# A change to a kernel

A Trainium2 kernel in raw Bass. Each change is traced through the code before it is run; then its result is given, and at the end why.

## The inputs

From the reference program:

~~~python
kernel_name = 'mk_sandwich_d1_jaxref_r4_6e304d'
~~~

The reference program's inputs, by name, type and shape:

~~~text
L0_attn_x: float32 [8, 1024, 256]
L0_attn_norm_w: float32 [256]
L0_attn_in_proj_w: float32 [256, 1024]
L0_attn_conv_w: float32 [512, 1, 4]
L0_attn_conv_b: float32 [512]
L0_attn_A_log: float32 [512, 16]
L0_attn_D: float32 [512]
L0_attn_x_proj_w: float32 [512, 33]
L0_attn_dt_proj_w: float32 [1, 512]
L0_attn_dt_proj_b: float32 [512]
L0_attn_out_proj_w: float32 [512, 256]
L0_ffn_gate_weight: float32 [16, 256]
L0_ffn_e_bias: float32 [16]
L0_ffn_gate_proj: float32 [16, 128, 256]
L0_ffn_up_proj: float32 [16, 128, 256]
L0_ffn_down_proj: float32 [16, 256, 128]
~~~

## The kernel

This version passes the check below. Parts that the changes do not touch are left out, as marked.

~~~python
from contextlib import ExitStack
import numpy as np
import concourse.bass as bass
from concourse import mybir
F32 = mybir.dt.float32
I32 = mybir.dt.int32
ALU = mybir.AluOpType
ACT = mybir.ActivationFunctionType
AX = mybir.AxisListType
P = 128
BATCH, SEQ, DM = 8, 1024, 256
DI, NS, TAPS = 512, 16, 4
NE, NG, DE, TOPK, TOPG = 16, 4, 128, 4, 2
CH = 256
TB = CH // P
KM = DM // P
MT = DI // P
NCH = SEQ // CH
NTILE = BATCH * MT
SG = 4
CB = P // SG
NSIG = NS // SG
NBETA = P // CB
UNITS = NSIG * NBETA
NA, NH, NTH = 2, 6, 3
SLOT = [0, 1, 2, 3, 4, 5, 0, 1, 2, 3, 0, 1, 4, 5, 2, 3]
POOL_BETAS = (1, 3)
PAIRS = NE // 2
STEPS = TB * PAIRS
TH = [n % NTH for n in range(STEPS - 1)] + [1]
HIST = TAPS - 1
assert len(SLOT) == UNITS == STEPS == len(TH)
LN_EPS, RMS_EPS = 1e-5, 1e-6
RSQRT_MAGIC = float(0x5F3759DF)
FIRST_F, FIRST_S, FIRST_Y, FIRST_P, FIRST_M, FIRST_Z = -NCH, 0, 1, NCH, NCH + 1, NCH + 2
PARTS = dict(F=FIRST_F, S=FIRST_S, Y=FIRST_Y, P=FIRST_P, M=FIRST_M, Z=FIRST_Z)
ALL = 99
PLAN = {1: dict(Y=2, F1=11), 2: dict(F1=ALL), 3: dict(Z=7), 4: dict(Z=7), 5: dict(Z=ALL, P1=2),
        6: dict(P1=7, F2=4), 7: dict(P1=7, F2=6), 8: dict(P1=8, F2=ALL), 9: dict(P1=8), 10: dict(P1=ALL),
        12: dict(F3=2), 13: dict(P2=9), 14: dict(P2=9), 15: dict(F3=ALL, P2=ALL)}
def segments():
    cuts = sorted({f for f in PARTS.values()} | {f + NTILE for f in PARTS.values()})
    out = []
    for a, b in zip(cuts, cuts[1:]):
        out.append((a, b, {p: f <= a < f + NTILE for p, f in PARTS.items()}))
    return out
def rsqrt_names(tag):
    return [f"{tag}_half", f"{tag}_guess"] + [f"{tag}_{s}{n}" for n in range(3) for s in ("a", "b", "y")]
TICK = {}
def settle(eng):
    if eng is TICK.get("engine"):
        eng.sem_inc(TICK["sem"], 1)
class Steps:
    def __init__(self, sem, names):
        self.sem, self.names, self.per, self.at = sem, names, len(names), 0
        assert len(set(names)) == len(names)
    def credit(self, eng):
        eng.sem_inc(self.sem, self.per)
    def done(self, ins, name):
        assert self.names[self.at % self.per] == name, (name, self.names[self.at % self.per])
        self.at += 1
        ins.then_inc(self.sem, 1)
    def wait(self, eng, it, name):
        eng.wait_ge(self.sem, it * self.per + (self.per + self.names.index(name) + 1))
        settle(eng)
def user_before(slots, n):
    m = n - 1
    while slots[m % len(slots)] != slots[n]:
        m -= 1
    return divmod(m, len(slots))
class Moves:
    def __init__(self, sem, n=1):
        self.sem, self.per = sem, 16 * n
    def credit(self, eng):
        eng.sem_inc(self.sem, self.per)
    def add(self, ins):
        ins.then_inc(self.sem, 16)
    def wait(self, eng, it):
        eng.wait_ge(self.sem, it * self.per + 2 * self.per)
        settle(eng)
def sandwich_kernel(nc, x, w_in, w_out, w_gu, w_dn, w_x, w_rt, cols, alog, ebias, consts, sel_dt, keep, out):
    with ExitStack() as ctx:
        def sb(name, shape, dt=F32):
            return ctx.enter_context(nc.sbuf_tensor(name, shape, dt))
        def pb(name):
            return ctx.enter_context(nc.psum_tensor(name, [P, 512], F32))
        def sem(name):
            return ctx.enter_context(nc.semaphore(name))
        def scratch(name, shape):
            return nc.dram_tensor(name, shape, F32, kind="Internal").ap()
# ... lines 91 to 97 left out
        x1_d = scratch("x1_d", (BATCH * SEQ, DM))
        def tokens(t, c):
            return t.rearrange("(c b p) h -> c p b h", b=TB, p=P)[c]
        def chunk(t, b, j):
            return t.rearrange("(b m p) (j t) -> b j p m t", m=MT, p=P, j=NCH)[b, j]
        def tile_of(t, i):
            return t.rearrange("(i p) t -> i p t", p=P)[i]
        Win = sb("Win", [P, KM, 2 * DI])
        Wout = sb("Wout", [P, MT, DM])
        Wgu = sb("Wgu", [P, KM, PAIRS, 4 * DE])
        Wdn = sb("Wdn", [P, NE, DM])
        Wx = sb("Wx", [P, MT, 2 * NS + 1])
        Wrt = sb("Wrt", [P, KM, NE])
        Cols = sb("Cols", [P, MT * (TAPS + 4) + KM])
        ADall = sb("ADall", [P, MT, UNITS + 1])
        Acur = sb("Acur", [P, UNITS])
        Ebias = sb("Ebias", [P, TB * NE])
        Cst = sb("Cst", [P, P + CB + NE * NE + NG * NG])
        SelDt = sb("SelDt", [2 * NS + 1, P])
        conv_w = Cols[:, 0:MT * TAPS].rearrange("p (m k) -> p m k", m=MT)
        conv_b, dt_w, dt_b, d_col = (Cols[:, MT * (TAPS + k):MT * (TAPS + k + 1)] for k in range(4))
        norm_w = Cols[:, MT * (TAPS + 4):MT * (TAPS + 4) + KM]
        ident = Cst[:, 0:P]
        sel_y = Cst[:, P:P + CB]
        before = Cst[:, P + CB:P + CB + NE * NE]
        before_g = Cst[:, P + CB + NE * NE:P + CB + NE * NE + NG * NG]
        fa = sb("fa", [P, 2 * TB * DM])
        xin = fa[:, 0:TB * DM].rearrange("p (b h) -> p b h", b=TB)
        xT = fa[:, TB * DM:].rearrange("p (q t) -> p q t", q=KM)
        low = fa[:, :].rearrange("p (m t) -> p m t", m=MT)
        xb = sb("xb", [P, MT, HIST + CH])
        xc = sb("xc", [P, MT, CH])
        sz = sb("sz", [P, MT, CH])
        xn = sz[:, 0:2, :]
        assert DM == CH and TB == 2
        dt = xb[:, :, HIST:HIST + CH]
# ... lines 134 to 143 left out
        dA = sb("dA", [P, NA, SEQ])
        hs = sb("hs", [P, NH, SEQ])
        yt = sb("yt", [P, SEQ])
        gt = sb("gt", [P, SEQ])
        y2 = sb("y2", [P, MT, CH])
        rn = sb("rn", [P, TB, DM])
        x1 = sb("x1", [P, TB, DM])
        x2T = sb("x2T", [P, KM, CH])
        p_st = sb("p_st", [P, TB, 6])
        p_mv = sb("p_mv", [P, TB, 2])
        p_w = sb("p_w", [P, 3, TB])
        R = rn[:, :, :].rearrange("p b h -> p (b h)")[:, 0:12 * TB * NE].rearrange("p (k e) -> p k e", k=12)
        assert MT * CH == 2 * TB * NE * NE
        RR = y2[:, :, :].rearrange("p (k m) t -> p k (m t)", k=2)
# ... lines 158 to 167 left out
        Y = [pb("Y0"), pb("Y1")]
        GU = [pb("GU0"), pb("GU1")]
        TR, MY, FB, PBK = pb("TR"), pb("MY"), pb("FB"), pb("PBK")
        f_dve = Steps(sem("f_dve"), ["bn0", "bn1", "both", "ag0", "ag1", "w1", "w2"] + rsqrt_names("r")
                      + ["xn0", "xn1", "xr0", "xr1"] + [f"c{k}{m}" for k in range(TAPS) for m in range(MT)]
                      + ["hist", "near", "lost", "dt", "dx"])
        f_pool = Steps(sem("f_pool"), ["ln"])
        f_pe = Steps(sem("f_pe"), ["tr", "ip0", "ip1", "ip2", "ip3", "xp", "db"])
        f_act = Steps(sem("f_act"), ["xT", "e0", "e1", "e2", "e3", "silu_z", "silu_x", "xd"]
                      + [f"{k}{m}" for m in range(MT) for k in ("abs", "relu")] + ["exp", "ln"])
# ... lines 178 to 183 left out
        y_dve = Steps(sem("y_dve"), ["skip0", "skip1"])
        y_pool = Steps(sem("y_pool"), ["gate"])
        route = (["sfc", "hi", "lo", "t1", "t2a", "t2b", "t2", "gs", "ggt", "geq", "gq", "ga", "gr", "gm",
                  "tmp", "gt", "eq", "eqb", "ad", "rk", "w", "ws", "we", "wr", "comb"])
        p_dve = Steps(sem("p_dve"), ["r", "bn0", "bn1", "both", "ag0", "ag1", "w1"] + rsqrt_names("r") + ["o0", "o1", "x1"]
                      + ["Bbn0", "Bbn1", "Bboth", "Bag0", "Bag1", "Bw1"] + rsqrt_names("q") + ["x20", "x21"] + route)
        p_pe = Steps(sem("p_pe"), ["op", "tr", "rt"])
        p_act = Steps(sem("p_act"), ["x2T", "sig"])
        m_in = Steps(sem("m_in"), ["x2m", "cm"])
        m_pe_g = Steps(sem("m_pe_g"), [f"g{n}" for n in range(STEPS)])
        m_pe_t = Steps(sem("m_pe_t"), [f"t{n}" for n in range(STEPS)])
        m_pe_d = Steps(sem("m_pe_d"), [f"d{n}" for n in range(STEPS)])
        m_th = Steps(sem("m_th"), [f"th{n}" for n in range(STEPS)])
        m_aT = Steps(sem("m_aT"), [f"aT{n}" for n in range(STEPS)])
        m_my = Steps(sem("m_my"), [f"my{b}" for b in range(TB)])
        m_dve = Steps(sem("m_dve"), [s for n in range(STEPS) for s in (f"a{n}", f"e{n}", f"f{n}")])
        z_dve = Steps(sem("z_dve"), ["bn0", "bn1", "both", "ag0", "ag1", "w1"] + rsqrt_names("r") + ["o0", "o1", "out"])
        ld_w = sem("ld_w")
        w_act, w_dve = sem("w_act"), sem("w_dve")
        ld_xin = Moves(sem("ld_xin"), 2)
        ld_dt = [Moves(sem(f"ld_dt{b}"), 2) for b in range(NBETA)]
        ld_bc = [Moves(sem(f"ld_bc{s}"), 2) for s in range(NSIG)]
        ld_yt, ld_y2, ld_p, ld_x1 = Moves(sem("ld_yt"), 2), Moves(sem("ld_y2")), Moves(sem("ld_p"), 2), Moves(sem("ld_x1"))
        st_xn, st_sz, st_xc, st_xd, st_dt, st_dx = (Moves(sem(f"st_{k}")) for k in ("xn", "sz", "xc", "xd", "dt", "dx"))
        st_y, st_x1, st_out = (Moves(sem(f"st_{k}")) for k in ("y", "x1", "out"))
        def of_u(beta):
            return s_up if beta in POOL_BETAS else s_u
        block = ctx.enter_context(nc.Block())
        weights = [(Win, w_in), (Cols, cols), (Cst, consts), (Wx, w_x), (SelDt, sel_dt), (Wout, w_out), (Wrt, w_rt),
                   (Ebias, ebias), (Wgu, w_gu), (Wdn, w_dn)]
        @block.sync
        def _(sp):
            TICK.update(engine=sp, sem=sem("sp_tick"))
            for m in (ld_xin, *ld_dt, *ld_bc, ld_yt, ld_y2, ld_p, ld_x1,
                      st_xn, st_sz, st_xc, st_xd, st_dt, st_dx, st_y, st_x1, st_out):
                m.credit(sp)
            sp.dma_start(ADall[:, :, :], alog).then_inc(ld_w, 16)
            for t, src in weights:
                full = t[tuple(slice(None) for _ in src.shape)]
                sp.dma_start(full, src).then_inc(ld_w, 16)
            def load_tile(i, betas=range(NBETA)):
                for beta in betas:
                    rows = slice(beta * CB, (beta + 1) * CB)
                    s_act.wait(sp, i - 1, f"dA{UNITS - NBETA + beta}")
                    ld_dt[beta].add(sp.dma_start(dtr[:, beta, :], tile_of(dt_d, i)[rows, :].partition_broadcast(SG)))
                    of_u(beta).wait(sp, i - 1, f"u{UNITS - NBETA + beta}")
                    ld_dt[beta].add(sp.dma_start(dxr[:, beta, :], tile_of(dx_d, i)[rows, :].partition_broadcast(SG)))
            def load_bc(b, sigmas=range(NSIG)):
                last = b * NCH - 1
                for s in sigmas:
                    end = (s + 1) * NBETA - 1
                    for k, t in enumerate((Bb, Cb)):
                        if k == 0:
                            for steps in (s_u, s_up):
                                steps.wait(sp, last, [u for u in steps.names if int(u[1:]) <= end][-1])
                        else:
                            s_hc.wait(sp, last, f"c{end}")
                        src = bc_d.rearrange("(b k s g) t -> b k s g t", b=BATCH, k=2, g=SG)[b, k, s]
                        ld_bc[s].add(sp.dma_start(t[:, s, :], src.unsqueeze(1).broadcast_to([SG, CB, SEQ])))
            def body(b, j, on, fetch, ends_row):
                i = b * NCH + j
                cf, cp, cz = i - FIRST_F, i - FIRST_P, i - FIRST_Z
                if on["F"]:
                    f_dve.wait(sp, cf - 1, "dt")
                    ld_xin.add(sp.dma_start(xin[:, :, :], tokens(x, cf)))
                    ld_xin.add(sp.dma_start(kp[:, :], keep[j]))
                if on["P"]:
                    p_dve.wait(sp, cp - 1, "comb")
                    st_x1.wait(sp, cp - 1)
                    ld_p.add(sp.dma_start(rn[:, :, :], tokens(xn_d, cp)))
                    ld_p.add(sp.dma_start(x1[:, :, :], tokens(x, cp)))
                if on["Z"]:
                    st_out.wait(sp, cz - 1)
                    st_x1.wait(sp, cz)
                    ld_x1.add(sp.dma_start(x1m[:, :, :], tokens(x1_d, cz)))
                if on["Y"]:
                    y_pool.wait(sp, i - FIRST_Y, "gate")
                    st_y.add(sp.dma_start(tile_of(y_d, i - FIRST_Y), yt[:, :]))
                if on["P"]:
                    if on["Y"]:
                        st_y.wait(sp, i - FIRST_Y)
                    p_dve.wait(sp, cp - 1, "comb")
                    ld_y2.add(sp.dma_start(y2[:, :, :], chunk(y_d, b - 1, j)))
                if on["S"]:
# ... lines 268 to 271 left out
                if on["F"]:
                    f_dve.wait(sp, cf, "xn1")
                    st_xn.add(sp.dma_start(tokens(xn_d, cf), xn[:, :, :]))
                if on["Z"]:
                    z_dve.wait(sp, cz, "out")
                    st_out.add(sp.dma_start(tokens(out, cz), x1m[:, :, :]))
                if on["F"]:
                    f_act.wait(sp, cf, "silu_z")
                    st_sz.add(sp.dma_start(chunk(sz_d, b + 1, j), sz[:, :, :]))
                    f_act.wait(sp, cf, "silu_x")
                    st_xc.add(sp.dma_start(chunk(xc_d, b + 1, j), xc[:, :, :]))
                if on["P"]:
                    p_dve.wait(sp, cp, "x1")
                    st_x1.add(sp.dma_start(tokens(x1_d, cp), x1[:, :, :]))
                if on["F"]:
                    f_act.wait(sp, cf, "xd")
                    st_xd.add(sp.dma_start(
                        bc_d.rearrange("(b r) (j t) -> b j r t", b=BATCH, j=NCH)[b + 1, j], xd[0:2 * NS, :]))
                    if fetch and ends_row:
                        st_xd.wait(sp, cf)
# ... lines 292 to 294 left out
                if on["F"]:
                    f_dve.wait(sp, cf, "dt")
                    st_dt.add(sp.dma_start(chunk(dt_d, b + 1, j), dt))
                    f_dve.wait(sp, cf, "dx")
                    st_dx.add(sp.dma_start(chunk(dx_d, b + 1, j), xc[:, :, :]))
                if fetch and ends_row:
# ... lines 301 to 306 left out
            def whole(b, j0, j1, on):
                if j1 == NCH:
                    j1 -= 1
                    if j1 > j0:
                        whole(b, j0, j1, on)
                    body(b, j1, on, -1 < b < BATCH - 1, True)
                elif j1 - j0 == 1:
                    body(b, j0, on, -1 < b < BATCH, False)
                else:
                    with sp.Fori(j0, j1) as j:
                        body(b, j, on, -1 < b < BATCH, False)
            parts_at = lambda i: next(on for a, e, on in segments() if a <= i < e)
            segs = segments()
            def row(b):
                j = 0
                while j < NCH:
                    i = b * NCH + j
                    seg = next(((a, e, on) for a, e, on in segs if a <= i < e), None)
                    if seg is None:
                        return
                    a, e, on = seg
                    j1 = min(NCH, e - b * NCH)
                    whole(b, j, j1, on)
                    j = j1
            row(-1)
            for st in (st_sz, st_xc, st_xd, st_dt, st_dx):
                st.wait(sp, NCH - 1)
            load_bc(0)
            load_tile(0)
            row(0)
            row(1)
# ... lines 338 to 343 left out
            row(BATCH)
            row(BATCH + 1)
            for st, n in ((st_xn, NTILE), (st_y, NTILE), (st_x1, NTILE), (st_out, NTILE)):
                st.wait(sp, n - 1)
        def run(eng, body):
            for a, e, on in segments():
                if e - a == 1:
                    body(a, on)
                else:
                    with eng.Fori(a - FIRST_F, e - FIRST_F) as k:
                        body(k, on, FIRST_F)
        @block.tensor
        def _(pe):
            for s in (f_pe, s_pe, p_pe, m_pe_g, m_pe_t, m_pe_d):
                s.credit(pe)
            pe.wait_ge(ld_w, 16 * (len(weights) + 1))
            pe.wait_ge(w_dve, 1)
            def body(k, on, base=0):
                i = k + base
                cf, cp, cm_, cz = i - FIRST_F, i - FIRST_P, i - FIRST_M, i - FIRST_Z
                def gate_up(n):
                    if n == 0:
                        m_in.wait(pe, cm_, "x2m")
                    g = GU[n % 2]
                    m_dve.wait(pe, cm_ if n >= 2 else cm_ - 1, f"f{(n - 2) % STEPS}")
                    b, p = divmod(n, PAIRS)
                    for q in range(KM):
                        mm = pe.matmul(g[:, :], x2m[:, q, b * P:(b + 1) * P], Wgu[:, q, p, :],
                                       start=(q == 0), stop=(q == KM - 1))
                    m_pe_g.done(mm, f"g{n}")
                def turn(c, n):
                    m_dve.wait(pe, c, f"f{n}")
                    m_aT.wait(pe, c if n >= 1 else c - 1, f"aT{(n - 1) % STEPS}")
                    for e in range(2):
                        mm = pe.transpose(TR[:, e * DE:(e + 1) * DE], th[:, TH[n], e * DE:(e + 1) * DE], ident)
                    m_pe_t.done(mm, f"t{n}")
                def down(c, n):
                    b, p = divmod(n, PAIRS)
                    m_aT.wait(pe, c, f"aT{n}")
                    if p == 0:
                        m_my.wait(pe, c if b else c - 1, f"my{(b - 1) % TB}")
                    for e in range(2):
                        mm = pe.matmul(MY[:, b * DM:(b + 1) * DM], aT[:, n % 2, e * DE:(e + 1) * DE],
                                       Wdn[:, 2 * p + e, :], start=(p == 0 and e == 0),
                                       stop=(p == PAIRS - 1 and e == 1))
                    m_pe_d.done(mm, f"d{n}")
                def add_states(tile, s):
                    if s == 0:
                        y_dve.wait(pe, tile - 1, "skip1")
                    s_hc.wait(pe, tile, f"c{(s + 1) * NBETA - 1}")
                    for h in range(2):
                        for beta in range(NBETA):
                            mm = pe.matmul(Y[h][beta * CB:(beta + 1) * CB, :], sel_y,
                                           hs[:, SLOT[s * NBETA + beta], h * 512:(h + 1) * 512],
                                           start=(s == 0), stop=(s == NSIG - 1), tile_position=(0, beta * CB))
                    s_pe.done(mm, f"y{s}")
                def f_turn():
                    f_dve.wait(pe, cf, "xr1")
                    f_act.wait(pe, cf - 1, f"relu{MT - 1}")
                    for q in range(KM):
                        for b in range(TB):
                            mm = pe.transpose(FB[:, q * CH + b * P:q * CH + (b + 1) * P],
                                              xin[:, b, q * P:(q + 1) * P], ident)
                    f_pe.done(mm, "tr")
                def f_in(r):
                    f_act.wait(pe, cf, "xT" if r == 0 else f"e{r - 1}")
                    for m in range(2):
                        for q in range(KM):
                            c0 = (2 * r + m) * P
                            mm = pe.matmul(FB[:, m * CH:(m + 1) * CH], Win[:, q, c0:c0 + P], xT[:, q, :],
                                           start=(q == 0), stop=(q == KM - 1))
                    f_pe.done(mm, f"ip{r}")
                def f_x():
                    f_act.wait(pe, cf, "silu_x")
                    for m in range(MT):
                        mm = pe.matmul(FB[0:2 * NS + 1, 0:CH], Wx[:, m, :], xc[:, m, :],
                                       start=(m == 0), stop=(m == MT - 1))
                    f_pe.done(mm, "xp")
                def f_dt():
                    f_act.wait(pe, cf, "xd")
                    f_pe.done(pe.matmul(FB[:, CH:2 * CH], SelDt[:, :], xd[:, :], start=True, stop=True), "db")
                def p_out():
                    ld_y2.wait(pe, cp)
                    p_act.wait(pe, cp - 1, "sig")
                    for b in range(TB):
                        for m in range(MT):
                            mm = pe.matmul(PBK[:, b * DM:(b + 1) * DM], y2[:, m, b * P:(b + 1) * P], Wout[:, m, :],
                                           start=(m == 0), stop=(m == MT - 1))
                    p_pe.done(mm, "op")
                def p_turn():
                    p_dve.wait(pe, cp, "x21")
                    for q in range(KM):
                        for b in range(TB):
                            mm = pe.transpose(PBK[:, q * CH + b * P:q * CH + (b + 1) * P],
                                              rn[:, b, q * P:(q + 1) * P], ident)
                    p_pe.done(mm, "tr")
                def p_route():
                    p_act.wait(pe, cp, "x2T")
                    for b in range(TB):
                        for q in range(KM):
                            mm = pe.matmul(PBK[:, b * NE:(b + 1) * NE], x2T[:, q, b * P:(b + 1) * P], Wrt[:, q, :],
                                           start=(q == 0), stop=(q == KM - 1))
                    p_pe.done(mm, "rt")
                at = {}
                if on["F"]:
                    at.update({(3, "F"): [f_turn], (4, "F"): [lambda: f_in(0)], (5, "F"): [lambda: f_in(1)],
                               (6, "F"): [lambda: f_in(2)], (7, "F"): [lambda: f_in(3)],
                               (10, "F"): [f_x], (11, "F"): [f_dt]})
                if on["P"]:
                    at.update({(5, "P"): [p_out], (11, "P"): [p_turn], (12, "P"): [p_route]})
                for n in range(STEPS):
                    if on["M"]:
                        gate_up(n)
                    for f in at.get((n, "F"), []) + at.get((n, "P"), []):
                        f()
                    for lag, step in ((2, turn), (3, down)):
                        if on["M"] and n >= lag:
                            step(cm_, n - lag)
                        if on["Z"] and n < lag:
                            step(cz, n - lag + STEPS)
                    if on["Y"] and n == 0:
                        add_states(i - FIRST_Y, NSIG - 1)
                    if on["S"] and n and n % NBETA == 0:
                        add_states(i, n // NBETA - 1)
            run(pe, body)
        @block.scalar
        def _(act):
            for s in (f_act, s_act, p_act, m_in, m_th, m_aT, m_my):
                s.credit(act)
            act.wait_ge(ld_w, 16 * (len(weights) + 1))
            act.activation(ADall[:, :, 0:UNITS], ADall[:, :, 0:UNITS], ACT.Exp).then_inc(w_act, 1)
            act.wait_ge(w_dve, 2)
            def body(k, on, base=0):
                i = k + base
                cf, cp, cm_, cz = i - FIRST_F, i - FIRST_P, i - FIRST_M, i - FIRST_Z
                def decay(n):
                    beta = n % NBETA
                    if n == 0:
                        s_act.wait(act, i - 1, f"dA{UNITS - 1}")
                        s_act.done(act.activation(Acur[:, :], ADall[:, i % MT, 0:UNITS], ACT.Copy), "ad")
                        s_act.wait(act, i, "ad")
                    if n < NBETA:
                        ld_dt[beta].wait(act, i)
                    s_sc.wait(act, i if n >= NA else i - 1, f"h{(n - NA) % UNITS}")
                    s_act.done(act.activation(dA[:, n % NA, :], dtr[:, beta, :], ACT.Exp, scale=Acur[:, n:n + 1]),
                               f"dA{n}")
                def tanh(n):
                    m_pe_g.wait(act, cm_, f"g{n}")
                    back, m = user_before(TH, n)
                    m_pe_t.wait(act, cm_ + back, f"t{m}")
                    m_th.done(act.activation(th[:, TH[n], :], GU[n % 2][:, 0:2 * DE], ACT.Tanh, scale=0.5), f"th{n}")
                def evac(c, n):
                    m_pe_t.wait(act, c, f"t{n}")
                    m_pe_d.wait(act, c if n >= 2 else c - 1, f"d{(n - 2) % STEPS}")
                    m_aT.done(act.activation(aT[:, n % 2, :], TR[:, 0:2 * DE], ACT.Copy), f"aT{n}")
                def evac_y(c, b):
                    m_pe_d.wait(act, c, f"d{(b + 1) * PAIRS - 1}")
                    z_dve.wait(act, c - 1, "o1")
                    m_my.done(act.activation(my[:, b, :], MY[:, b * DM:(b + 1) * DM], ACT.Copy), f"my{b}")
                def f_xT():
                    f_pe.wait(act, cf, "tr")
                    f_pe.wait(act, cf - 1, "ip3")
                    f_act.done(act.activation(xT[:, :, :], FB[:, :].rearrange("p (q t) -> p q t", q=KM), ACT.Copy), "xT")
                def f_ev(r):
                    f_pe.wait(act, cf, f"ip{r}")
                    src = FB[:, :].rearrange("p (m t) -> p m t", m=2)
                    if r < 2:
                        if r == 0:
                            f_dve.wait(act, cf - 1, "dx")
                            st_dt.wait(act, cf - 1)
                        dst = xb[:, 2 * r:2 * r + 2, HIST:HIST + CH]
                    else:
                        if r == 2:
                            st_xn.wait(act, cf)
                        dst = sz[:, 2 * r - 4:2 * r - 2, :]
                    f_act.done(act.activation(dst, src, ACT.Copy), f"e{r}")
                def f_silu():
                    f_act.wait(act, cf, "e3")
                    f_act.done(act.activation(sz[:, :, :], sz[:, :, :], ACT.Silu), "silu_z")
                    f_dve.wait(act, cf, f"c3{MT - 1}")
                    f_act.done(act.activation(xc[:, :, :], xc[:, :, :], ACT.Silu), "silu_x")
                def f_xd():
                    f_pe.wait(act, cf, "xp")
                    st_xd.wait(act, cf - 1)
                    f_act.done(act.activation(xd[:, :], FB[0:2 * NS + 1, 0:CH], ACT.Copy), "xd")
                def f_sp():
                    f_pe.wait(act, cf, "db")
                    st_sz.wait(act, cf)
                    f_dve.wait(act, cf, "hist")
                    for m in range(MT):
                        wb = dict(scale=dt_w[:, m:m + 1], bias=dt_b[:, m:m + 1])
                        f_act.done(act.activation(sz[:, m, :], FB[:, CH:2 * CH], ACT.Abs, **wb), f"abs{m}")
                        f_act.done(act.activation(dt[:, m, :], FB[:, CH:2 * CH], ACT.Relu, **wb), f"relu{m}")
                    f_act.wait(act, cf, f"abs{MT - 1}")
                    f_act.done(act.activation(sz[:, :, :], sz[:, :, :], ACT.Exp, scale=-1.0), "exp")
                def f_ln():
                    f_dve.wait(act, cf, "lost")
                    f_act.done(act.activation(sz[:, :, :], sz[:, :, :], ACT.Ln, bias=1.0), "ln")
                def p_x2T():
                    p_pe.wait(act, cp, "tr")
                    m_in.wait(act, cp - 1, "x2m")
                    p_act.done(act.activation(x2T[:, :, :], PBK[:, :].rearrange("p (q t) -> p q t", q=KM), ACT.Copy), "x2T")
                def p_sig():
                    p_pe.wait(act, cp, "rt")
                    p_dve.wait(act, cp - 1, "comb")
                    p_act.done(act.activation(R[:, 0, :], PBK[:, 0:TB * NE], ACT.Sigmoid), "sig")
                def take_x():
                    m_pe_g.wait(act, cm_ - 1, f"g{STEPS - 1}")
                    p_act.wait(act, cm_, "x2T")
                    m_in.done(act.activation(x2m[:, :, :], x2T[:, :, :], ACT.Copy), "x2m")
                def take_c():
                    m_dve.wait(act, cm_ - 1, f"f{STEPS - 1}")
                    p_dve.wait(act, cm_, "comb")
                    m_in.done(act.activation(cm[:, :], comb[:, :], ACT.Copy), "cm")
                for n in range(STEPS):
# ... lines 559 to 573 left out
                    if on["Z"]:
                        if n < 2:
                            evac(cz, n - 2 + STEPS)
                        if n == 2:
                            evac_y(cz, 1)
                    if on["F"]:
                        if n == 3:
                            f_xT()
                        if 4 <= n < 8:
                            f_ev(n - 4)
                        if n == 9:
                            f_silu()
                        if n == 10:
                            f_xd()
                        if n == 11:
                            f_sp()
                        if n == 13:
                            f_ln()
                    if on["P"]:
                        if n == 11:
                            p_x2T()
                        if n == 12:
                            p_sig()
            run(act, body)
        @block.gpsimd
        def _(pool):
            for s in (s_up, s_hc, y_pool, f_pool):
                s.credit(pool)
            def body(k, on, base=0):
                i = k + base
                cf = i - FIRST_F
                def inputs(n):
                    s, beta = divmod(n, NBETA)
                    if s == 0:
                        ld_dt[beta].wait(pool, i)
                    ld_bc[s].wait(pool, i // NCH)
                    back, m = user_before(SLOT, n)
                    s_pe.wait(pool, i + back, f"y{m // NBETA}")
                    s_up.done(pool.tensor_tensor(hs[:, SLOT[n], :], dxr[:, beta, :], Bb[:, s, :], ALU.mult), f"u{n}")
                for n in range(UNITS):
                    if on["S"]:
                        for m in range(0 if n == 0 else n + 2, min(n + 3, UNITS)):
                            if m % NBETA in POOL_BETAS:
                                inputs(m)
                    if on["F"] and n == 14:
                        f_act.wait(pool, cf, "ln")
                        f_pool.done(pool.tensor_tensor(low, low, sz[:, :, :], ALU.add), "ln")
                    if on["Y"] and n == 2:
                        y_dve.wait(pool, i - FIRST_Y, "skip1")
                        y_pool.done(pool.tensor_tensor(yt[:, :], yt[:, :], gt[:, :], ALU.mult), "gate")
                    if on["S"]:
                        s_sc.wait(pool, i, f"h{n}")
                        if n % NBETA == 0:
                            ld_bc[n // NBETA].wait(pool, i // NCH)
                        h = hs[:, SLOT[n], :]
                        s_hc.done(pool.tensor_tensor(h, h, Cb[:, n // NBETA, :], ALU.mult), f"c{n}")
            run(pool, body)
        @block.vector
        def _(dve):
            for s in (f_dve, s_u, s_sc, y_dve, p_dve, m_dve, z_dve):
                s.credit(dve)
            dve.wait_ge(ld_w, 16 * (len(weights) + 1))
            for q in range(KM):
                ins = dve.tensor_scalar(Win[:, q, :], Win[:, q, :], norm_w[:, q:q + 1], None, ALU.mult)
            ins.then_inc(w_dve, 1)
            dve.wait_ge(w_act, 1)
            dve.tensor_scalar(ADall[:, :, 0:UNITS], ADall[:, :, 0:UNITS], -1.0, None, ALU.mult).then_inc(w_dve, 1)
            dve.memset(xb[:, :, :], 0.0).then_inc(w_dve, 1)
            dve.wait_ge(w_dve, 3)
            def body(k, on, base=0):
                i = k + base
                cf, cp, cm_, cz, iy = i - FIRST_F, i - FIRST_P, i - FIRST_M, i - FIRST_Z, i - FIRST_Y
                def op(steps, it, name, emit, *after):
                    for a in after[-1:]:
                        steps.wait(dve, it, a)
                    steps.done(emit(), name)
                def rsqrt(steps, it, tag, w, after):
# ... lines 651 to 658 left out
                    for n in range(3):
# ... lines 660 to 667 left out
                        yield
                def stats(steps, it, pre, src, st, mv, after):
                    for b in range(TB):
                        op(steps, it, f"{pre}bn{b}", lambda: dve.bn_stats(st[:, b, :], src[:, b, :]), *after)
                        yield
                    op(steps, it, f"{pre}both", lambda: dve.memset(mark[:, :], 0.0), f"{pre}bn1")
                    for b in range(TB):
                        op(steps, it, f"{pre}ag{b}", lambda: dve.bn_aggr(mv[:, b, :], st[:, b, :]))
                        yield
# ... lines 677 to 695 left out
                def part_f2():
                    st_dx.wait(dve, cf - 1)
                    f_act.wait(dve, cf, "e1")
                    for t in range(TAPS):
                        for m in range(MT):
# ... lines 701 to 708 left out
                            yield
                    op(f_dve, cf, "hist", lambda: dve.tensor_scalar(
                        xb[:, :, 0:HIST], xb[:, :, CH:CH + HIST], kp[:, 0:1], None, ALU.mult))
                    yield
                def part_f3():
                    f_act.wait(dve, cf, "exp")
                    op(f_dve, cf, "near", lambda: dve.tensor_scalar(low, sz[:, :, :], 1.0, -1.0, ALU.add, ALU.add))
                    yield
                    op(f_dve, cf, "lost", lambda: dve.tensor_tensor(low, sz[:, :, :], low, ALU.subtract), "near")
                    yield
                    f_pool.wait(dve, cf, "ln")
                    op(f_dve, cf, "dt", lambda: dve.tensor_tensor(dt, dt, low, ALU.add))
                    yield
                    st_xc.wait(dve, cf)
                    f_pe.wait(dve, cf, "xp")
                    op(f_dve, cf, "dx", lambda: dve.tensor_tensor(xc[:, :, :], dt, xc[:, :, :], ALU.mult), "dt")
                    yield
                def inputs(n):
                    s, beta = divmod(n, NBETA)
                    if s == 0:
                        ld_dt[beta].wait(dve, i)
                    if beta == 0:
                        ld_bc[s].wait(dve, i // NCH)
                    back, m = user_before(SLOT, n)
                    s_pe.wait(dve, i + back, f"y{m // NBETA}")
                    s_u.done(dve.tensor_tensor(hs[:, SLOT[n], :], dxr[:, beta, :], Bb[:, s, :], ALU.mult), f"u{n}")
                def scan(n):
                    s_act.wait(dve, i, f"dA{n}")
                    of_u(n % NBETA).wait(dve, i, f"u{n}")
                    s_sc.done(dve.tensor_tensor_scan(hs[:, SLOT[n], :], dA[:, n % NA, :], hs[:, SLOT[n], :], 0.0,
                                                     ALU.mult, ALU.add), f"h{n}")
                def part_y():
                    s_pe.wait(dve, iy, f"y{NSIG - 1}")
                    ld_yt.wait(dve, iy)
                    for h in range(2):
                        op(y_dve, iy, f"skip{h}", lambda: dve.scalar_tensor_tensor(
                            out=yt[:, h * 512:(h + 1) * 512], in0=yt[:, h * 512:(h + 1) * 512],
                            scalar=ADall[:, iy % MT, UNITS:UNITS + 1], in1=Y[h][:, :], op0=ALU.mult, op1=ALU.add))
                        yield
                def part_p():
                    p_pe.wait(dve, cp, "op")
                    ld_p.wait(dve, cp)
                    op(p_dve, cp, "r", lambda: dve.tensor_tensor(
                        rn[:, :, :], PBK[:, :].rearrange("p (b h) -> p b h", b=TB), rn[:, :, :], ALU.add))
                    yield
                    yield from stats(p_dve, cp, "", rn, p_st, p_mv, ("r",))
                    op(p_dve, cp, "w1", lambda: dve.tensor_scalar(p_w[:, 0, :], p_mv[:, :, 1], LN_EPS, None, ALU.add), "ag1")
                    yield
                    yield from rsqrt(p_dve, cp, "r", p_w, "w1")
                    for b in range(TB):
                        op(p_dve, cp, f"o{b}", lambda: dve.tensor_scalar(
                            rn[:, b, :], rn[:, b, :], p_mv[:, b, 0:1], p_w[:, 1, b:b + 1], ALU.subtract, ALU.mult), "r_y2")
                        yield
                    op(p_dve, cp, "x1", lambda: dve.tensor_tensor(x1[:, :, :], rn[:, :, :], x1[:, :, :], ALU.add), "o1")
                    yield
                    yield from stats(p_dve, cp, "B", x1, p_st, p_mv, ("x1",))
                    op(p_dve, cp, "Bw1", lambda: dve.tensor_scalar(p_w[:, 0, :], p_mv[:, :, 1], LN_EPS, None, ALU.add), "Bag1")
                    yield
                    yield from rsqrt(p_dve, cp, "q", p_w, "Bw1")
                    for b in range(TB):
                        op(p_dve, cp, f"x2{b}", lambda: dve.tensor_scalar(
                            rn[:, b, :], x1[:, b, :], p_mv[:, b, 0:1], p_w[:, 1, b:b + 1], ALU.subtract, ALU.mult), "q_y2")
                        yield
                def part_p2():
                    p_act.wait(dve, cp, "sig")
                    G = TB * NG
                    score, sfc, tmp, w = (R[:, k, :] for k in (0, 1, 2, 3))
# ... lines 776 to 867 left out
                def big(n):
                    if on["S"]:
                        for m in range(0 if n == 0 else n + 1, min(n + 2, UNITS)):
                            if m % NBETA not in POOL_BETAS:
                                inputs(m)
                                yield
                        scan(n)
                        yield
                    if on["M"]:
                        yield from expert(n)
# ... lines 878 to 887 left out
def kernel(**inputs):
# ... lines 889 to 896 left out
    alog = g["attn_A_log"].reshape(MT, NBETA, CB, NSIG, SG).transpose(4, 2, 0, 3, 1).reshape(P, MT, UNITS)
# ... lines 898 to 900 left out
    before = (i_[None, :] < i_[:, None]).astype(np.float32).reshape(1, -1)
    before_g = (j_[None, :] < j_[:, None]).astype(np.float32).reshape(1, -1)
    sel_dt = np.zeros((2 * NS + 1, P), np.float32)
# ... lines 904 to 906 left out
    arrays = dict(
        x=np.ascontiguousarray(g["attn_x"].reshape(BATCH * SEQ, DM)),
        w_in=tiles(g["attn_in_proj_w"]),
        w_out=tiles(g["attn_out_proj_w"]),
        w_gu=tiles(np.concatenate([gate, up], axis=2)),
        w_dn=np.ascontiguousarray(g["ffn_down_proj"].transpose(2, 0, 1)),
        w_x=tiles(g["attn_x_proj_w"][:, order]),
        w_rt=tiles(np.ascontiguousarray(g["ffn_gate_weight"].T)),
        cols=np.concatenate([conv, col(g["attn_conv_b"]), col(g["attn_dt_proj_w"]), col(g["attn_dt_proj_b"]),
                             col(g["attn_D"]), tiles(g["attn_norm_w"].reshape(DM, 1))[:, :, 0]], axis=1),
        alog=np.concatenate([alog, col(g["attn_D"])[:, :, None]], axis=2),
        ebias=np.broadcast_to(np.tile(g["ffn_e_bias"], TB), (P, TB * NE)),
        consts=np.concatenate([eye, np.tile(np.eye(CB, dtype=np.float32), (SG, 1)),
                               np.broadcast_to(before, (P, NE * NE)), np.broadcast_to(before_g, (P, NG * NG))], axis=1),
        sel_dt=sel_dt,
# ... lines 922 to 925 left out
    for name, a in arrays.items():
        a = np.ascontiguousarray(a)
        feed[f"in_{name}"] = a
        args.append(nc.dram_tensor(f"in_{name}", a.shape, mybir.dt.from_np(a.dtype), kind="ExternalInput").ap())
    o = nc.dram_tensor("out_0", (BATCH * SEQ, DM), F32, kind="ExternalOutput").ap()
# ... lines 931 to 934 left out
~~~

## The check

Each version is built for the chip and then run in the instruction-level simulator with its race detector on. The run must end, and the outputs must be finite and agree with the reference within bounds. A version can fail by a data race, a semaphore race, a deadlock, NaN or inf, wrong values, a read of memory that it has not written, or a refusal by the build. The simulator fills memory that was never written with NaN and refuses most reads of bytes that still belong to an earlier tile. The race detector takes semaphore waits and drains, with what follows from them, as order. Queue order serves between TensorE's matmuls and transposes, except in the row-tile case below; on another engine it does not order a compute instruction's write after an earlier compute instruction's read, whatever the distance. It also counts as data races, when nothing orders them, two engines on one PSUM bank and 32-partition quadrant, reads included; two matmuls from different row tiles of one tiling mode into one bank and quadrant; and two Pool instructions in which different Q7 cores both read or both write the same 16 partitions, the cores being counted from each operand's start partition. A wait on an engine's compute instruction covers its earlier compute instructions. Most reads of SBUF or PSUM bytes last written under another tensor's name are refused, padding included.

## Change 1, to the kernel above

~~~diff
--- before.py
+++ after.py
@@ -35,9 +35,9 @@
 FIRST_F, FIRST_S, FIRST_Y, FIRST_P, FIRST_M, FIRST_Z = -NCH, 0, 1, NCH, NCH + 1, NCH + 2
 PARTS = dict(F=FIRST_F, S=FIRST_S, Y=FIRST_Y, P=FIRST_P, M=FIRST_M, Z=FIRST_Z)
 ALL = 99
-PLAN = {1: dict(Y=2, F1=11), 2: dict(F1=ALL), 3: dict(Z=7), 4: dict(Z=7), 5: dict(Z=ALL, P1=2),
-        6: dict(P1=7, F2=4), 7: dict(P1=7, F2=6), 8: dict(P1=8, F2=ALL), 9: dict(P1=8), 10: dict(P1=ALL),
-        12: dict(F3=2), 13: dict(P2=9), 14: dict(P2=9), 15: dict(F3=ALL, P2=ALL)}
+PLAN = {0: dict(F1=9), 1: dict(Y=2, F1=ALL), 3: dict(Z=7), 4: dict(Z=7), 5: dict(Z=ALL, F2=4),
+        6: dict(F2=7), 7: dict(P1=7, F2=ALL), 8: dict(P1=10), 9: dict(P1=10), 10: dict(P1=ALL),
+        11: dict(F3=2), 13: dict(P2=9), 14: dict(P2=9, F3=ALL), 15: dict(P2=ALL)}
 def segments():
     cuts = sorted({f for f in PARTS.values()} | {f + NTILE for f in PARTS.values()})
     out = []
@@ -121,10 +121,10 @@
         sel_y = Cst[:, P:P + CB]
         before = Cst[:, P + CB:P + CB + NE * NE]
         before_g = Cst[:, P + CB + NE * NE:P + CB + NE * NE + NG * NG]
-        fa = sb("fa", [P, 2 * TB * DM])
-        xin = fa[:, 0:TB * DM].rearrange("p (b h) -> p b h", b=TB)
-        xT = fa[:, TB * DM:].rearrange("p (q t) -> p q t", q=KM)
-        low = fa[:, :].rearrange("p (m t) -> p m t", m=MT)
+        xin = sb("xin", [P, TB, DM])
+        fx = sb("fx", [P, 2 * TB * DM])
+        xT = fx[:, TB * DM:].rearrange("p (q t) -> p q t", q=KM)
+        low = fx[:, :].rearrange("p (m t) -> p m t", m=MT)
         xb = sb("xb", [P, MT, HIST + CH])
         xc = sb("xc", [P, MT, CH])
         sz = sb("sz", [P, MT, CH])
@@ -147,7 +147,7 @@
         gt = sb("gt", [P, SEQ])
         y2 = sb("y2", [P, MT, CH])
         rn = sb("rn", [P, TB, DM])
-        x1 = sb("x1", [P, TB, DM])
+        x1 = fx[:, 0:TB * DM].rearrange("p (b h) -> p b h", b=TB)
         x2T = sb("x2T", [P, KM, CH])
         p_st = sb("p_st", [P, TB, 6])
         p_mv = sb("p_mv", [P, TB, 2])
@@ -187,7 +187,7 @@
                   "tmp", "gt", "eq", "eqb", "ad", "rk", "w", "ws", "we", "wr", "comb"])
         p_dve = Steps(sem("p_dve"), ["r", "bn0", "bn1", "both", "ag0", "ag1", "w1"] + rsqrt_names("r") + ["o0", "o1", "x1"]
                       + ["Bbn0", "Bbn1", "Bboth", "Bag0", "Bag1", "Bw1"] + rsqrt_names("q") + ["x20", "x21"] + route)
-        p_pe = Steps(sem("p_pe"), ["op", "tr", "rt"])
+        p_pe = Steps(sem("p_pe"), ["op0", "op1", "tr", "rt"])
         p_act = Steps(sem("p_act"), ["x2T", "sig"])
         m_in = Steps(sem("m_in"), ["x2m", "cm"])
         m_pe_g = Steps(sem("m_pe_g"), [f"g{n}" for n in range(STEPS)])
@@ -198,7 +198,7 @@
         m_my = Steps(sem("m_my"), [f"my{b}" for b in range(TB)])
         m_dve = Steps(sem("m_dve"), [s for n in range(STEPS) for s in (f"a{n}", f"e{n}", f"f{n}")])
         z_dve = Steps(sem("z_dve"), ["bn0", "bn1", "both", "ag0", "ag1", "w1"] + rsqrt_names("r") + ["o0", "o1", "out"])
-        ld_w = sem("ld_w")
+        ld_w, ld_w2 = sem("ld_w"), sem("ld_w2")
         w_act, w_dve = sem("w_act"), sem("w_dve")
         ld_xin = Moves(sem("ld_xin"), 2)
         ld_dt = [Moves(sem(f"ld_dt{b}"), 2) for b in range(NBETA)]
@@ -209,18 +209,18 @@
         def of_u(beta):
             return s_up if beta in POOL_BETAS else s_u
         block = ctx.enter_context(nc.Block())
-        weights = [(Win, w_in), (Cols, cols), (Cst, consts), (Wx, w_x), (SelDt, sel_dt), (Wout, w_out), (Wrt, w_rt),
-                   (Ebias, ebias), (Wgu, w_gu), (Wdn, w_dn)]
+        early = [(ADall, alog), (Cst, consts), (Cols, cols), (Win, w_in), (Wx, w_x), (SelDt, sel_dt)]
+        late = [(Wout, w_out), (Wrt, w_rt), (Ebias, ebias), (Wgu, w_gu), (Wdn, w_dn)]
         @block.sync
         def _(sp):
             TICK.update(engine=sp, sem=sem("sp_tick"))
             for m in (ld_xin, *ld_dt, *ld_bc, ld_yt, ld_y2, ld_p, ld_x1,
                       st_xn, st_sz, st_xc, st_xd, st_dt, st_dx, st_y, st_x1, st_out):
                 m.credit(sp)
-            sp.dma_start(ADall[:, :, :], alog).then_inc(ld_w, 16)
-            for t, src in weights:
-                full = t[tuple(slice(None) for _ in src.shape)]
-                sp.dma_start(full, src).then_inc(ld_w, 16)
+            def load_weights(lot, done):
+                for t, src in lot:
+                    sp.dma_start(t[tuple(slice(None) for _ in src.shape)], src).then_inc(done, 16)
+            load_weights(early, ld_w)
             def load_tile(i, betas=range(NBETA)):
                 for beta in betas:
                     rows = slice(beta * CB, (beta + 1) * CB)
@@ -244,14 +244,16 @@
                 i = b * NCH + j
                 cf, cp, cz = i - FIRST_F, i - FIRST_P, i - FIRST_Z
                 if on["F"]:
-                    f_dve.wait(sp, cf - 1, "dt")
+                    f_pe.wait(sp, cf - 1, "tr")
                     ld_xin.add(sp.dma_start(xin[:, :, :], tokens(x, cf)))
+                    f_dve.wait(sp, cf - 1, "hist")
                     ld_xin.add(sp.dma_start(kp[:, :], keep[j]))
                 if on["P"]:
                     p_dve.wait(sp, cp - 1, "comb")
                     st_x1.wait(sp, cp - 1)
+                    f_dve.wait(sp, cf - 1 if on["F"] else NTILE - 1, "dt")
                     ld_p.add(sp.dma_start(rn[:, :, :], tokens(xn_d, cp)))
-                    ld_p.add(sp.dma_start(x1[:, :, :], tokens(x, cp)))
+                    ld_p.add(sp.dma_start(x1, tokens(x, cp)))
                 if on["Z"]:
                     st_out.wait(sp, cz - 1)
                     st_x1.wait(sp, cz)
@@ -282,7 +284,7 @@
                     st_xc.add(sp.dma_start(chunk(xc_d, b + 1, j), xc[:, :, :]))
                 if on["P"]:
                     p_dve.wait(sp, cp, "x1")
-                    st_x1.add(sp.dma_start(tokens(x1_d, cp), x1[:, :, :]))
+                    st_x1.add(sp.dma_start(tokens(x1_d, cp), x1))
                 if on["F"]:
                     f_act.wait(sp, cf, "xd")
                     st_xd.add(sp.dma_start(
@@ -328,7 +330,11 @@
                     j1 = min(NCH, e - b * NCH)
                     whole(b, j, j1, on)
                     j = j1
-            row(-1)
+            lead_in = parts_at(-NCH)
+            body(-1, 0, lead_in, False, False)
+            load_weights(late, ld_w2)
+            with sp.Fori(1, NCH) as j:
+                body(-1, j, lead_in, False, False)
             for st in (st_sz, st_xc, st_xd, st_dt, st_dx):
                 st.wait(sp, NCH - 1)
             load_bc(0)
@@ -347,6 +353,8 @@
                 st.wait(sp, n - 1)
         def run(eng, body):
             for a, e, on in segments():
+                if a == FIRST_P:
+                    eng.wait_ge(ld_w2, 16 * len(late))
                 if e - a == 1:
                     body(a, on)
                 else:
@@ -356,7 +364,7 @@
         def _(pe):
             for s in (f_pe, s_pe, p_pe, m_pe_g, m_pe_t, m_pe_d):
                 s.credit(pe)
-            pe.wait_ge(ld_w, 16 * (len(weights) + 1))
+            pe.wait_ge(ld_w, 16 * len(early))
             pe.wait_ge(w_dve, 1)
             def body(k, on, base=0):
                 i = k + base
@@ -422,14 +430,14 @@
                 def f_dt():
                     f_act.wait(pe, cf, "xd")
                     f_pe.done(pe.matmul(FB[:, CH:2 * CH], SelDt[:, :], xd[:, :], start=True, stop=True), "db")
-                def p_out():
-                    ld_y2.wait(pe, cp)
-                    p_act.wait(pe, cp - 1, "sig")
-                    for b in range(TB):
-                        for m in range(MT):
-                            mm = pe.matmul(PBK[:, b * DM:(b + 1) * DM], y2[:, m, b * P:(b + 1) * P], Wout[:, m, :],
-                                           start=(m == 0), stop=(m == MT - 1))
-                    p_pe.done(mm, "op")
+                def p_out(b):
+                    if b == 0:
+                        ld_y2.wait(pe, cp)
+                        p_act.wait(pe, cp - 1, "sig")
+                    for m in range(MT):
+                        mm = pe.matmul(PBK[:, b * DM:(b + 1) * DM], y2[:, m, b * P:(b + 1) * P], Wout[:, m, :],
+                                       start=(m == 0), stop=(m == MT - 1))
+                    p_pe.done(mm, f"op{b}")
                 def p_turn():
                     p_dve.wait(pe, cp, "x21")
                     for q in range(KM):
@@ -446,16 +454,14 @@
                     p_pe.done(mm, "rt")
                 at = {}
                 if on["F"]:
-                    at.update({(3, "F"): [f_turn], (4, "F"): [lambda: f_in(0)], (5, "F"): [lambda: f_in(1)],
-                               (6, "F"): [lambda: f_in(2)], (7, "F"): [lambda: f_in(3)],
-                               (10, "F"): [f_x], (11, "F"): [f_dt]})
+                    at.update({2: [f_turn], 3: [lambda: f_in(0)], 4: [lambda: f_in(1)], 5: [lambda: f_in(2)],
+                               6: [lambda: f_in(3)], 9: [f_x], 10: [f_dt]})
                 if on["P"]:
-                    at.update({(5, "P"): [p_out], (11, "P"): [p_turn], (12, "P"): [p_route]})
+                    for n, f in ((5, lambda: p_out(0)), (6, lambda: p_out(1)), (11, p_turn), (12, p_route)):
+                        at[n] = at.get(n, []) + [f]
                 for n in range(STEPS):
                     if on["M"]:
                         gate_up(n)
-                    for f in at.get((n, "F"), []) + at.get((n, "P"), []):
-                        f()
                     for lag, step in ((2, turn), (3, down)):
                         if on["M"] and n >= lag:
                             step(cm_, n - lag)
@@ -465,12 +471,14 @@
                         add_states(i - FIRST_Y, NSIG - 1)
                     if on["S"] and n and n % NBETA == 0:
                         add_states(i, n // NBETA - 1)
+                    for f in at.get(n, []):
+                        f()
             run(pe, body)
         @block.scalar
         def _(act):
             for s in (f_act, s_act, p_act, m_in, m_th, m_aT, m_my):
                 s.credit(act)
-            act.wait_ge(ld_w, 16 * (len(weights) + 1))
+            act.wait_ge(ld_w, 16 * len(early))
             act.activation(ADall[:, :, 0:UNITS], ADall[:, :, 0:UNITS], ACT.Exp).then_inc(w_act, 1)
             act.wait_ge(w_dve, 2)
             def body(k, on, base=0):
@@ -503,7 +511,7 @@
                 def f_xT():
                     f_pe.wait(act, cf, "tr")
                     f_pe.wait(act, cf - 1, "ip3")
-                    f_act.done(act.activation(xT[:, :, :], FB[:, :].rearrange("p (q t) -> p q t", q=KM), ACT.Copy), "xT")
+                    f_act.done(act.activation(xT, FB[:, :].rearrange("p (q t) -> p q t", q=KM), ACT.Copy), "xT")
                 def f_ev(r):
                     f_pe.wait(act, cf, f"ip{r}")
                     src = FB[:, :].rearrange("p (m t) -> p m t", m=2)
@@ -577,17 +585,17 @@
                         if n == 2:
                             evac_y(cz, 1)
                     if on["F"]:
-                        if n == 3:
+                        if n == 2:
                             f_xT()
-                        if 4 <= n < 8:
-                            f_ev(n - 4)
+                        if 3 <= n < 7:
+                            f_ev(n - 3)
+                        if n == 8:
+                            f_silu()
                         if n == 9:
-                            f_silu()
+                            f_xd()
                         if n == 10:
-                            f_xd()
-                        if n == 11:
                             f_sp()
-                        if n == 13:
+                        if n == 12:
                             f_ln()
                     if on["P"]:
                         if n == 11:
@@ -615,7 +623,7 @@
                         for m in range(0 if n == 0 else n + 2, min(n + 3, UNITS)):
                             if m % NBETA in POOL_BETAS:
                                 inputs(m)
-                    if on["F"] and n == 14:
+                    if on["F"] and n == 13:
                         f_act.wait(pool, cf, "ln")
                         f_pool.done(pool.tensor_tensor(low, low, sz[:, :, :], ALU.add), "ln")
                     if on["Y"] and n == 2:
@@ -632,7 +640,7 @@
         def _(dve):
             for s in (f_dve, s_u, s_sc, y_dve, p_dve, m_dve, z_dve):
                 s.credit(dve)
-            dve.wait_ge(ld_w, 16 * (len(weights) + 1))
+            dve.wait_ge(ld_w, 16 * len(early))
             for q in range(KM):
                 ins = dve.tensor_scalar(Win[:, q, :], Win[:, q, :], norm_w[:, q:q + 1], None, ALU.mult)
             ins.then_inc(w_dve, 1)
@@ -712,6 +720,9 @@
                     yield
                 def part_f3():
                     f_act.wait(dve, cf, "exp")
+                    if on["P"]:
+                        st_x1.wait(dve, cp)
+                        p_dve.wait(dve, cp, "x21")
                     op(f_dve, cf, "near", lambda: dve.tensor_scalar(low, sz[:, :, :], 1.0, -1.0, ALU.add, ALU.add))
                     yield
                     op(f_dve, cf, "lost", lambda: dve.tensor_tensor(low, sz[:, :, :], low, ALU.subtract), "near")
@@ -746,7 +757,7 @@
                             scalar=ADall[:, iy % MT, UNITS:UNITS + 1], in1=Y[h][:, :], op0=ALU.mult, op1=ALU.add))
                         yield
                 def part_p():
-                    p_pe.wait(dve, cp, "op")
+                    p_pe.wait(dve, cp, f"op{TB - 1}")
                     ld_p.wait(dve, cp)
                     op(p_dve, cp, "r", lambda: dve.tensor_tensor(
                         rn[:, :, :], PBK[:, :].rearrange("p (b h) -> p b h", b=TB), rn[:, :, :], ALU.add))
@@ -759,7 +770,7 @@
                         op(p_dve, cp, f"o{b}", lambda: dve.tensor_scalar(
                             rn[:, b, :], rn[:, b, :], p_mv[:, b, 0:1], p_w[:, 1, b:b + 1], ALU.subtract, ALU.mult), "r_y2")
                         yield
-                    op(p_dve, cp, "x1", lambda: dve.tensor_tensor(x1[:, :, :], rn[:, :, :], x1[:, :, :], ALU.add), "o1")
+                    op(p_dve, cp, "x1", lambda: dve.tensor_tensor(x1, rn[:, :, :], x1, ALU.add), "o1")
                     yield
                     yield from stats(p_dve, cp, "B", x1, p_st, p_mv, ("x1",))
                     op(p_dve, cp, "Bw1", lambda: dve.tensor_scalar(p_w[:, 0, :], p_mv[:, :, 1], LN_EPS, None, ALU.add), "Bag1")
~~~

### Trace

**Step 1. Inventory, in diff order.**
- PLAN: DVE pieces move. F1 goes to slots 0-1, F2 to 5-7, P1 to 7-10, F3 to 11 and 14.
- `fa` becomes `xin` (own tensor) plus `fx`. `xT` and `low` lie in `fx`, and `x1` becomes the first half of `fx`.
- `p_pe` names: `op` becomes `op0`, `op1`.
- New semaphore `ld_w2`; weights split into `early` (6) and `late` (5).
- SP body: the xin load waits on `f_pe` tr, the kp load on hist, and the x1 load also on dt.
- `row(-1)` becomes one body, the late loads, then `Fori(1, NCH)`.
- `run` waits on `ld_w2` at `FIRST_P`.
- PE: `p_out(b)` is split, F work comes one slot earlier, and F/P work is placed after turn, down and add_states.
- ACT F work and the Pool `ln` come one slot earlier.
- DVE: `near` gains two waits when P is on; `r` waits on `op1`.

Partly left out and not judged: body, expert, kernel, part_f, part_f2, part_p2, part_z, rsqrt, shuffle.

**Step 2. Space and operand forms.** Before: `fa` 4096 B and `x1` 2048 B per partition. After: `xin` 2048 B and `fx` 4096 B. The total is unchanged. `x1` is now an AP and is used as `x1`, `x1[:, b, :]` and `src[:, b, :]`, the forms `low` and the old `xin` view already take. `xin` is a tensor indexed with three subscripts in the printed uses. All accesses to the shared bytes go under the name `fx`.

**Step 3. Weights.** `load_weights(early, ld_w)` gives 6 × 16 = 96, and PE, ACT and DVE wait for `16 * len(early)` = 96. The lead-in reads Win, Wx, SelDt, Cols, Cst and ADall, all early. Wout, Wrt and Ebias belong to P (first i = 4), Wgu and Wdn to M (first i = 5). The segment cuts are -4, 0, 1, 4, 5, 6, 28, 32, 33, 36, 37, 38, so `if a == FIRST_P` fires at 4 on every engine that calls `run`, with 5 × 16 = 80. That is the full count, the only value that the Trainium skill's DMA page accepts as landed. Nobody reads late weights sooner.

**Step 4. Lead-in on SP.** `body(-1, 0, ...)` has cf = 0, then the loop runs j = 1, 2, 3 with cf = j. Together that is cf 0..3, as before. The earlier call passed `ends_row=True` at j = 3 but fetch False, and the visible tests are `fetch and ends_row`. The late DMAs are issued after `f_dve.wait(sp, 0, "dx")`, which needs early weights only. No cycle forms.

**Step 5. Does the earlier xin load overwrite live data?** Load cf waits `f_pe.wait(sp, cf - 1, "tr")`. The transposes read xin, and `f_turn` waited `xr1`, which covers DVE's statistics and in-place writes. For cf = 0 the wait is met by the credit. kp is read by hist, and its load waits for hist of cf-1. Could increments of two trips mix on `ld_xin`? The xin load cf+1 needs tr of cf, hence DVE past `ld_xin` of cf with both DMAs landed. The counts stay separate.

**Step 6. What did the removed wait on dt protect?** The old chain put all of trip cf after dt of cf-1.
- `xT`: ACT writes it at cf over bytes that DVE's dt of cf-1 read as `low`. `f_xT` waits tr of cf, which follows xr1 of cf on DVE; that count lies beyond dt of cf-1 and covers it.
- `sz` through `xn`: Pool's `ln` and DVE's near and lost read it at cf-1. DVE passed `f_pool.wait(dve, cf, "ln")` before dt, and that Pool step followed ACT's ln, which waited for lost. The next F1 on DVE comes later still.
- The `st_sz` read: `f_sp` waits `st_sz` before `exp`, which DVE awaited.
- FB: `f_turn` keeps its own wait on relu.
- xb: `f_ev(0)` keeps dx and st_dt.

Each leftover hazard has its own line.

**Step 7. x1 against low, both directions.** Middle trip i = 10: cf = 14, cp = 6.
- The x1 load waits dt of cf 13. dt is the last reader of `low`, after Pool's write. It also waits comb and st_x1 of cp 5.
- `near` at cf 14 overwrites x1 of cp 6. Readers: the x1 op, the B statistics and x20/x21 on DVE, and the store DMA. `p_dve.wait(dve, cp, "x21")` and `st_x1.wait(dve, cp)` cover them.
- Same-queue order would not serve a write after a read, but the x21 wait is an explicit one.

First overlap i = 4: cf-1 = 7, cp = 0. Last i = 27: cf = 31, cp = 23. At i = 28 F is off, and the load waits dt of `NTILE - 1` = 31, the final one. From 28 to 35 no new `low` write exists. Printed part_p does not read x1 after x21.

**Step 8. xT against x1 and low.** x1 occupies columns 0..511 and xT 512..1023, so they are disjoint. `near` covers xT as well; PE's ip3 read precedes db, abs and exp, which `near` awaits. Ordered.

**Step 9. Can the new waits hang?** `near` runs in DVE slot 11, and P1 is ALL at slot 10, so x21 is already issued. The x1 store on SP stands after gate (Pool 2), xn1 (DVE 1), out (DVE 5), silu_z and silu_x (ACT 8, from DVE 7). All come before slot 11.

**Step 10. The rest of the pipeline by slot.**
- xr1 DVE 1; tr PE 2; xT ACT 2; ip0 PE 3; e0 ACT 3; e1 ACT 4; F2 DVE 5.
- e2 ACT 5 needs st_xn, which SP issues after xn1. ip3 PE 6, e3 ACT 6.
- c33 DVE 7; silu ACT 8; xp PE 9; xd ACT 9; db PE 10; exp ACT 10; near and lost DVE 11; ln ACT 12; Pool 13; dt DVE 14.

Every F stage has moved one slot earlier together. PE at slot 2 does turn(0) and the Z down(15) before f_turn, while ACT does the evacuations before f_xT, so both orders agree. DVE slot 0 waits `ld_xin` of cf, the first DMA pair of SP's body i; SP gets there needing only trip i-1 results.

Pool at 13 first does inputs(15): SLOT 3, earlier user 9, so it waits y2. PE issues y2 at slot 12, now before p_route. No loop there.

**Step 11. The split p_out.** PBK columns 0..255 are finished by op0 at slot 5, and op1 at slot 6 starts with `start=(m == 0)`. By the Trainium skill's PSUM page this clears the bank's bits, not its data, and group 0 has no further accumulation. The only next reader, `r`, waits `op1`, so no engine reads the bank between. The old PBK reader is covered by sig of cp-1. The other printed `p_pe` waits use tr and rt, which remain.

**Step 12. Weighing.** No printed line leaves a hazard open. The riskiest new access is `near` writing over x1 in `fx` while its store may be in flight. `st_x1.wait(dve, cp)` closes it, and the reverse direction is closed by SP's dt wait. What remains is the hidden part of part_f and the generator scheduling. The forecast is that the version passes.

Verdict before the run: it passes the check (chance of passing: 88 in 100).

### Result

The version passed the check.

## Why change 1 passed

A near version failed with a data race:

~~~text
RaceCondition: Single-core race (core 0)
WRITE(fx) without proper synchronization with prior op READ(fx) which is DVE instruction #547, but this WRITE is only synchronized with DVE instructions through #546.
Prior Instruction I-7063 : DVE TensorScalarPtr wait:S[p_dve]>=103 out=[dt.float32@rn_set:[[512, 128], [1, 256]]] in=[dt.float32@fx_set:[[1024, 128], [1, 256]], dt.float32@p_mv_set:[[4, 128], [1, 1]], dt.float32@p_w_set+2:[[6, 128], [1, 1]]] op0=AluOpType.subtract reverse0=False op1=AluOpType.mult reverse1=False apply_transpose=False is_tensor_scalar_addr=False is_scalar_tensor_tensor=False is_tensor_tensor_scan=False negate_second_output=False  update:S[p_dve]++1
[cut]
~~~

From that version to this one:

~~~diff
--- before.py
+++ after.py
@@ -723,4 +723,5 @@
                     if on["P"]:
                         st_x1.wait(dve, cp)
+                        p_dve.wait(dve, cp, "x21")
                     op(f_dve, cf, "near", lambda: dve.tensor_scalar(low, sz[:, :, :], 1.0, -1.0, ALU.add, ALU.add))
                     yield
~~~

`x1` is now the first half of `fx`, and `low` covers all of `fx`, so `near` writes over bytes that part P has just read. The place most easily broken is the last of those reads.

The near version had `st_x1.wait(dve, cp)` but not `p_dve.wait(dve, cp, "x21")`. The store behind `st_x1` waits only for `x1`, so it says nothing about the later reads by `x20` and `x21`. The message names a DVE read of `fx` with output `rn_set` at offset 0 and `p_w_set+2`. That is `x20`, with b = 0. Its `wait:S[p_dve]>=103` is 65 + 38, the `q_y2` wait of cp = 0, so it belongs to the first P trip. The write was synchronized only through #546, and the read is #547. The message does not print the writer; it is likely `near`, the instruction that the added line precedes.

The added line waits for `x21`, and by the check's rule a wait on an engine's compute instruction covers its earlier compute instructions, so `x20` is covered too. The deciding rule is also the check's: on an engine other than TensorE, queue order does not order a compute instruction's write after an earlier compute instruction's read. In the other direction, SP's wait on "dt" before the `x1` load keeps the load behind the last use of `low`. The simulator pass settles nothing about the chip.

The trace in hindsight. The forecast was right. Step 7 decided it: it names both waits before `near` and says that queue order would not serve a write after a read. Step 12 names only `st_x1.wait(dve, cp)`, which closes the store; the line the near run turns on is the `x21` wait given in step 7. Step 5 rested on left-out lines for the `ld_xin` wait and the in-place writes to `xin`, and steps 9 and 10 for the generator scheduling that places DVE work by PLAN. The pass settles those doubts for the simulator.

To carry over. When two tensors are made to share bytes, check the first write of the new owner against the last compute read of the old one, on the same engine too: a wait on a store issued before that read does not cover it.
